# A change to a kernel

A Trainium2 kernel in raw Bass. Each change is traced through the code before it is run; then its result is given, and at the end why.

## The inputs

From the reference program:

~~~python
kernel_name = 'mk_conv_seq_d4_conv_nchw512_r4_c5c19c'
~~~

The reference program's inputs, by name, type and shape:

~~~text
x: float32 [2, 128, 16, 16]
L0_conv_norm_w: float32 [128]
L0_conv_norm_b: float32 [128]
L0_conv_qkv_w: float32 [384, 128]
L0_conv_qkv_b: float32 [384]
L0_conv_proj_w: float32 [128, 128]
L0_conv_proj_b: float32 [128]
L1_conv_wq: float32 [16, 128]
L1_conv_bq: float32 [16]
L1_conv_wk: float32 [16, 128]
L1_conv_bk: float32 [16]
L1_conv_wv: float32 [16, 128]
L1_conv_bv: float32 [16]
L1_conv_w_so: float32 [128, 16]
L1_conv_b_so: float32 [128]
L1_conv_wcq: float32 [128, 128]
L1_conv_bcq: float32 [128]
L1_conv_wck: float32 [128, 128]
L1_conv_bck: float32 [128]
L1_conv_wcv: float32 [128, 128]
L1_conv_bcv: float32 [128]
L1_conv_gamma: float32 [1]
L1_conv_beta: float32 [1]
L2_conv_gn_gamma: float32 [128]
L2_conv_gn_beta: float32 [128]
L2_conv_wq: float32 [128, 128]
L2_conv_bq: float32 [128]
L2_conv_wk: float32 [128, 128]
L2_conv_bk: float32 [128]
L2_conv_wv: float32 [128, 128]
L2_conv_bv: float32 [128]
L2_conv_wo: float32 [128, 128]
L2_conv_bo: float32 [128]
L3_conv_bias: float32 [128]
L3_conv_up_filter: float32 [12]
L3_conv_down_filter: float32 [12]
~~~

## The kernel

This version passes the check below. Parts that the changes do not touch are left out, as marked.

~~~python
from contextlib import ExitStack
import concourse.bass as bass
from concourse import mybir
F32 = mybir.dt.float32
F32R = mybir.dt.float32r
I32 = mybir.dt.int32
ALU = mybir.AluOpType
ACT = mybir.ActivationFunctionType
AX = mybir.AxisListType
C = 128
B = 2
S = 16
N = S * S
NT = N // 128
HEADS, HD = 8, 16
QUAD = 4
GROUPS = B * HEADS // QUAD
COMBOS = 4
IC = C // 8
TAPS = 12
BANDS = 8
PADROWS = 22
PADTOP = 3
EPS0, EPS2 = 1e-5, 1e-6
SLOPE, GAIN = 0.2, 2.0 ** 0.5
SCALE0 = HD ** -0.5
SCALE2 = C ** -0.5
RSQRT_SEED = 1597463007.0
COLS = ("norm_w norm_b qb kb vb pb gn_w gn_b bq bk bv bo bcv b_so gamma beta l3b "
        "q1b k1b q1b_lo k1b_lo q1_lo k1_lo").split()
COL = {name: i for i, name in enumerate(COLS)}
E_AVG, E_ID, E_ID32, E_SHIFT, E_COLS = 0, 128, 256, 288, 290
E_WIDTH = E_COLS + len(COLS)
A_PROJ, A_QK1, A_CQK, A_CV = 0, 128, 256, 512
A_WIDTH = 640
L_Q, L_K, L_V, L_O, L_UR, L_UC, L_DR, L_DC = 0, 128, 256, 384, 512, 516, 548, 556
L_WIDTH = L_DC + S
def build(nc, x_in, early_in, wqkv_in, mid_in, small_in, rows_in, late_in, out):
    with ExitStack() as ctx:
        def sb(name, shape, dt=F32):
            return ctx.enter_context(nc.sbuf_tensor(name, shape, dt))
        def sem(name):
            return ctx.enter_context(nc.semaphore(name))
        bank = [ctx.enter_context(nc.psum_tensor(f"bank{i}", [128, 512], F32)) for i in range(8)]
        PASS1, PASS2, UBANK, TBANK = bank[0:2], bank[4:7], bank[2:4], bank[7]
        K0, K1, K2, K3 = (bank[0], bank[4]), (bank[1], bank[5]), (bank[2], bank[3]), (bank[7], bank[6])
        x = sb("x", [C, B, N])
        early = sb("early", [128, E_WIDTH])
        wqkv = sb("wqkv", [C, 3 * C])
        mid = sb("mid", [C, A_WIDTH])
        small = sb("small", [IC, 2 * C + 1])
        rows = sb("rows", [128, 2 * C])
        late = sb("late", [128, L_WIDTH])
        avg, ident = early[:, E_AVG:E_AVG + 128], early[:, E_ID:E_ID + 128]
        def col(name, n=128):
            i = E_COLS + COL[name]
            return early[0:n, i:i + 1]
        split_sel = sb("split_sel", [C, 4, 4, 128], F32R)
        identr = sb("identr", [128, 128], F32R)
        shift_sel = sb("shift_sel", [128, 2, 128], F32R)
        wfold = sb("wfold", [C, 2, C])
        derived = sb("derived", [C, 8])
        PB, B1, BCV, BQ2, B2, T0, T1 = (derived[:, i:i + 1] for i in range(7))
        upm = sb("upm", [128, 4, 32])
        stat_raw = sb("stat_raw", [C, B, 6])
        stat = sb("stat", [C, B, 2])
        gstat = sb("gstat", [C, B, 2])
        gn = sb("gn", [C, 10, B])
        hn = sb("hn", [C, B, N])
        q_hi, q_lo = sb("q_hi", [C, B, N], F32R), sb("q_lo", [C, B, N], F32R)
        k_hi, k_lo = sb("k_hi", [C, B, N], F32R), sb("k_lo", [C, B, N], F32R)
        qs, ks = sb("qs", [128, 4, B, N], F32R), sb("ks", [128, 4, B, N], F32R)
        vt = sb("vt", [128, B, NT, HEADS, 32])
        negmax = sb("negmax", [128, 2, NT, 2, 2])
        nm = sb("nm", [128, 2, NT, 2, 64], F32R)
        nmt = sb("nmt", [128, 2, N], F32R)
        p0 = sb("p0", [128, 2, NT, 2, 2, N])
        us = sb("us", [128, B, 512])
        rsum = sb("rsum", [128, B, NT * HEADS])
        un = sb("un", [128, B, NT * HEADS, HD])
# ... lines 81 to 85 left out
        cqk = sb("cqk", [128, B, NT, 2 * C])
        v1t = sb("v1t", [128, B, NT, C])
        vc = sb("vc", [C, B, N])
        red1 = sb("red1", [128, B, 3, NT + 1])
        p1 = sb("p1", [128, B, NT, N])
        p1n = sb("p1n", [128, B, NT, N])
        p1t = sb("p1t", [128, B, NT, N])
        pc = sb("pc", [128, B, 2, C])
        pct = sb("pct", [128, B, C])
        x1b = sb("x1b", [C, B, N])
        x2 = sb("x2", [C, B, N])
        stat_raw2 = sb("stat_raw2", [C, B, 6])
        stat2 = sb("stat2", [C, B, 2])
        gstat2 = sb("gstat2", [C, B, 2])
        gn2 = sb("gn2", [C, B, 16])
        hn2 = sb("hn2", [C, B, N])
        q2, k2 = sb("q2", [C, B, N]), sb("k2", [C, B, N])
        v2t = sb("v2t", [128, B, NT, C])
        red2 = sb("red2", [128, B, 3, NT])
        p2 = sb("p2", [128, B, NT, N])
        p2n = sb("p2n", [128, B, NT, N])
        p2t = sb("p2t", [128, B, NT, N])
        x2b = sb("x2b", [C, B, N])
        xpad = sb("xpad", [C, B, PADROWS * S])
        xt = sb("xt", [128, B, BANDS, C])
        sloped = sb("sloped", [128, B, BANDS, C])
        z = sb("z", [128, B, BANDS, C])
        down = sb("down", [128, 128])
        y = sb("y", [C, B, N])
        s = {name: sem(name) for name in (
            "x_in early_in wqkv_in mid_in small_in rows_in late_in out_done "
            "sel_zero sel_made identr_made shift_made nm_zero vt_ones pad_zero xb_made x1b_made x2b_made "
            "dve_chain stat_made gavg_made hn_made q_made k_made v_made fold_made fold_saved derived_made "
            "q_hi_made k_hi_made q_lo_made k_lo_made vt_made tile_made tile_saved_act tile_saved_dve "
            "pass1_made max_made nm_made nmt_made nmt_saved pass2_made exp_made pv_made "
            "us_saved ut_made un_made unt_made oc_saved proj_made x1_made "
            "q1_made k1_made lo1_made qk1_saved cqk_made cqk_saved v1_made v1_saved "
            "s1_made max1_made exp1_made p1n_made p1t_made p1t_saved "
            "e_made maxe_made expe_made pc_made pct_made pct_saved o1_made x2_made "
            "stat2_made gavg2_made hn2_made q2_made k2_made v2_made q2_saved k2_saved v2_saved "
            "s2_made max2_made exp2_made p2n_made p2t_made p2t_saved o2_made x3_made "
            "xt_made xt_saved_act xt_saved_dve up_made sloped_made z_made upm_made down_saved "
            "y_made y_saved").split()}
        block = ctx.enter_context(nc.Block())
        @block.sync
        def _(sp):
            sp.dma_start(x[:, :, :], x_in.rearrange("b c n -> c b n")).then_inc(s["x_in"], 16)
            sp.dma_start(wqkv[:, :], wqkv_in).then_inc(s["wqkv_in"], 16)
            sp.dma_start(small[:, :], small_in).then_inc(s["small_in"], 16)
            sp.dma_start(late[:, :], late_in).then_inc(s["late_in"], 16)
            for b in range(B):
                sp.wait_ge(s["y_saved"], b + 1)
                sp.dma_start(out[b], y[:, b, :]).then_inc(s["out_done"], 16)
            sp.wait_ge(s["out_done"], 16 * B)
        @block.gpsimd
        def _(pool):
            pool.memset(split_sel[:, :, :, :].bitcast(F32), 0.0).then_inc(s["sel_zero"], 1)
            pool.memset(nm[:, :, :, :, :].bitcast(F32), 0.0).then_inc(s["nm_zero"], 1)
            pool.wait_ge(s["early_in"], 16)
            pool.wait_ge(s["sel_zero"], 1)
            pool.wait_ge(s["nm_zero"], 1)
            for p in range(4):
                block32 = early[32 * p:32 * p + 32, E_ID32:E_ID32 + 32].rearrange("p (h d) -> p h d", h=2)
                src = block32.unsqueeze(2).broadcast_to([32, 2, 2, HD])
                for kind, first, step in ((0, 0, 1), (1, 2, 1), (2, 0, 2), (3, 1, 2)):
                    dst = split_sel[32 * p:32 * p + 32, kind, p, :].rearrange(
                        "p (h r d) -> p h r d", h=2, r=COMBOS)[:, :, first:first + step + 1:step, :]
                    pool.tensor_copy(dst, src).then_inc(s["sel_made"], 1)
                pool.wait_ge(s["sel_made"], 4 * p + 4)
            pool.tensor_copy(identr[:, :], ident).then_inc(s["identr_made"], 1)
            pool.tensor_copy(shift_sel[:, :, :], early[:, E_SHIFT:E_SHIFT + 2].unsqueeze(2)
                             .broadcast_to([128, 2, 128])).then_inc(s["shift_made"], 1)
            pool.memset(vt[:, :, :, :, HD:32], 1.0).then_inc(s["vt_ones"], 1)
            pool.memset(xpad[:, :, :], 0.0).then_inc(s["pad_zero"], 1)
            pool.wait_ge(s["x_in"], 16)
            pool.wait_ge(s["derived_made"], 1)
            pool.tensor_scalar(xb[:, :, :], x[:, :, :], PB, None, ALU.add).then_inc(s["xb_made"], 1)
            for b in range(B):
                pool.wait_ge(s["x1_made"], b + 1)
                pool.tensor_scalar(x1b[:, b, :], x1[:, b, :], 2.0, B1, ALU.mult, ALU.add).then_inc(s["x1b_made"], 1)
            for b in range(B):
                pool.wait_ge(s["x2_made"], b + 1)
                pool.tensor_scalar(x2b[:, b, :], x2[:, b, :], B2, None, ALU.add).then_inc(s["x2b_made"], 1)
        @block.tensor
        def _(pe):
            def mm(o, lhsT, rhs, start=True, stop=True):
                return pe.matmul(o, lhsT, rhs, start=start, stop=stop, skip_group_check=True)
            def project0():
                pe.wait_ge(s["early_in"], 16)
                pe.wait_ge(s["stat_made"], 1)
                mm(TBANK[:, 0:2 * B], avg, stat[:, :, :].rearrange("p b k -> p (b k)")).then_inc(s["gavg_made"], 1)
                pe.wait_ge(s["wqkv_in"], 16)
                pe.wait_ge(s["hn_made"], B)
                flat = hn[:, :, :].rearrange("p b n -> p (b n)")
                mm(bank[0][:, :], wqkv[:, 0:C], flat).then_inc(s["q_made"], 1)
                mm(bank[1][:, :], wqkv[:, C:2 * C], flat).then_inc(s["k_made"], 1)
                for t in range(B * NT):
                    last = mm(bank[2][:, t * C:(t + 1) * C], flat[:, t * 128:(t + 1) * 128], wqkv[:, 2 * C:3 * C])
                last.then_inc(s["v_made"], 1)
            def fold():
                pe.wait_ge(s["mid_in"], 16)
                pe.wait_ge(s["small_in"], 16)
                pe.wait_ge(s["late_in"], 16)
                mm(bank[3][:, 0:C], small[:, 0:C], small[:, C:2 * C])
                mm(bank[3][:, C:2 * C], late[:, L_V:L_V + C], late[:, L_O:L_O + C])
                mm(bank[3][:, 256:257], mid[:, A_PROJ:A_PROJ + C], col("vb"))
                mm(bank[3][:, 257:258], small[:, C:2 * C], small[:, 2 * C:2 * C + 1])
                mm(bank[3][:, 258:259], late[:, L_O:L_O + C], col("bv")).then_inc(s["fold_made"], 1)
            def tile(i):
                p, kind = i // 2, 2 * (i % 2)
                hi, lo = (q_hi, q_lo) if kind == 0 else (k_hi, k_lo)
                if i == 0:
                    pe.wait_ge(s["sel_made"], 16)
                if i < 2:
                    pe.wait_ge(s["k_hi_made" if kind else "q_hi_made"], 1)
                if i >= 3:
                    before = i - 3
# ... lines 203 to 208 left out
                if i < 2:
                    pe.wait_ge(s["k_lo_made" if kind else "q_lo_made"], 1)
                mm(o[:, :], split_sel[:, kind + 1, p, :], lo[:, :, :].rearrange("p b n -> p (b n)"),
                   False, True).then_inc(s["tile_made"], 1)
            def pass1(G, u):
                b, g, nt, hh, n = G // 2, G % 2, u // 2, u % 2, 4 * G + u
# ... lines 215 to 236 left out
            def pass2(G, v):
                b, g, mt, hh, n = G // 2, G % 2, v // 2, v % 2, 4 * G + v
                if n >= 3:
                    pe.wait_ge(s["exp_made"], n - 2)
                r = slice(64 * hh, 64 * hh + 64)
                for pp in range(2):
                    mm(PASS2[n % 3][:, pp * N:(pp + 1) * N], ks[r, 2 * g + pp, b, mt * 128:(mt + 1) * 128],
                       qs[r, 2 * g + pp, b, :], pp == 0, False)
# ... lines 245 to 254 left out
            def values(G, mt):
# ... lines 256 to 259 left out
                if G == 2 and mt == 0:
                    pe.wait_ge(s["fold_saved"], 1)
                    pe.wait_ge(s["derived_made"], 1)
                pe.wait_ge(s["exp_made"], 4 * G + 2 * mt + 2)
                for j in range(QUAD):
# ... lines 265 to 267 left out
            def untangle(b):
                pe.wait_ge(s["us_saved"], b + 1)
                for nt in range(NT):
                    for g in range(2):
                        t = nt * 2 + g
                        last = pe.transpose(UBANK[b][:, t * 128:(t + 1) * 128],
                                            us[:, b, g * N + nt * 128:g * N + (nt + 1) * 128], ident)
                last.then_inc(s["ut_made"], 1)
            def heads_to_rows(b):
                pe.wait_ge(s["un_made"], b + 1)
                for nt in range(NT):
                    last = pe.transpose(UBANK[b][:, nt * 128:(nt + 1) * 128],
                                        un[:, b, nt * HEADS:(nt + 1) * HEADS, :].rearrange("p h d -> p (h d)"), ident)
                last.then_inc(s["unt_made"], 1)
            def project_out(b):
                pe.wait_ge(s["oc_saved"], b + 1)
                mm(UBANK[b][:, N:2 * N], mid[:, A_PROJ:A_PROJ + C], oc[:, b, :]).then_inc(s["proj_made"], 1)
            def queries1(b):
                pe.wait_ge(s["x1_made"], b + 1)
                if b == 0:
                    pe.wait_ge(s["max_made"], 4 * GROUPS)
                else:
                    pe.wait_ge(s["exp_made"], 4 * GROUPS)
                mm(K0[b][0:64, 0:N], mid[:, A_QK1:A_QK1 + 64], x1[:, b, :]).then_inc(s["q1_made"], 1)
                mm(K3[b][0:64, 0:N], mid[:, A_QK1 + 64:A_QK1 + 128], x1[:, b, :]).then_inc(s["k1_made"], 1)
            def channels1(b):
                for nt in range(NT):
                    last = mm(K1[b][:, nt * N:(nt + 1) * N], x1[:, b, nt * 128:(nt + 1) * 128],
                              mid[:, A_CQK:A_CQK + 2 * C])
                last.then_inc(s["cqk_made"], 1)
            def values1(b):
                pe.wait_ge(s["fold_saved"], 1)
                for nt in range(NT):
                    mm(K2[b][:, nt * 128:(nt + 1) * 128], x1[:, b, nt * 128:(nt + 1) * 128], wfold[:, 0, :])
                mm(K2[b][:, N:2 * N], mid[:, A_CV:A_CV + C], x1[:, b, :]).then_inc(s["v1_made"], 1)
            def scores1(b):
                pe.wait_ge(s["qk1_saved"], 2 * b + 2)
                for nt in range(NT):
                    last = mm(K0[b][:, nt * N:(nt + 1) * N], qk1[:, b, 0, nt * 128:(nt + 1) * 128], qk1[:, b, 1, :])
                last.then_inc(s["s1_made"], 1)
            def channel_scores1(b):
                pe.wait_ge(s["cqk_saved"], b + 1)
                for nt in range(NT):
                    last = mm(K3[b][:, 0:C], cqk[:, b, nt, 0:C], cqk[:, b, nt, C:2 * C], nt == 0, nt == NT - 1)
                last.then_inc(s["e_made"], 1)
            def turn_p1(b):
                for nt in range(NT):
                    pe.wait_ge(s["p1n_made"], NT * b + nt + 1)
                    for mt in range(NT):
                        last = pe.transpose(K1[b][:, mt * N + nt * 128:mt * N + (nt + 1) * 128],
                                            p1n[:, b, nt, mt * 128:(mt + 1) * 128], ident)
                last.then_inc(s["p1t_made"], 1)
            def turn_pc(b):
                pe.wait_ge(s["pc_made"], b + 1)
                pe.transpose(K3[b][:, 0:C], pc[:, b, 1, :], ident).then_inc(s["pct_made"], 1)
            def output1(b):
                pe.wait_ge(s["v1_saved"], b + 1)
                pe.wait_ge(s["pct_saved"], b + 1)
                mm(K2[b][:, 0:N], pct[:, b, :], vc[:, b, :], True, False)
                pe.wait_ge(s["p1t_saved"], b + 1)
                for mt in range(NT):
                    last = mm(K2[b][:, 0:N], v1t[:, b, mt, :], p1t[:, b, mt, :], False, mt == NT - 1)
                last.then_inc(s["o1_made"], 1)
            def average2(b):
                pe.wait_ge(s["stat2_made"], b + 1)
                mm(K2[b][:, 0:2], avg, stat2[:, b, :]).then_inc(s["gavg2_made"], 1)
            def project2(b):
                pe.wait_ge(s["hn2_made"], b + 1)
                mm(K0[b][:, 0:N], late[:, L_Q:L_Q + C], hn2[:, b, :]).then_inc(s["q2_made"], 1)
                mm(K1[b][:, 0:N], late[:, L_K:L_K + C], hn2[:, b, :]).then_inc(s["k2_made"], 1)
            def values2(b):
                for nt in range(NT):
                    last = mm(K3[b][:, nt * 128:(nt + 1) * 128], hn2[:, b, nt * 128:(nt + 1) * 128], wfold[:, 1, :])
                last.then_inc(s["v2_made"], 1)
            def scores2(b):
                pe.wait_ge(s["q2_saved"], b + 1)
                pe.wait_ge(s["k2_saved"], b + 1)
                for nt in range(NT):
                    last = mm(K2[b][:, nt * N:(nt + 1) * N], q2[:, b, nt * 128:(nt + 1) * 128], k2[:, b, :])
                last.then_inc(s["s2_made"], 1)
            def turn_p2(b):
                for nt in range(NT):
                    pe.wait_ge(s["p2n_made"], NT * b + nt + 1)
                    for mt in range(NT):
                        last = pe.transpose(K0[b][:, mt * N + nt * 128:mt * N + (nt + 1) * 128],
                                            p2n[:, b, nt, mt * 128:(mt + 1) * 128], ident)
                last.then_inc(s["p2t_made"], 1)
            def output2(b):
                pe.wait_ge(s["v2_saved"], b + 1)
                pe.wait_ge(s["p2t_saved"], b + 1)
                for mt in range(NT):
                    last = mm(K1[b][:, 0:N], v2t[:, b, mt, :], p2t[:, b, mt, :], mt == 0, mt == NT - 1)
                last.then_inc(s["o2_made"], 1)
            def windows3(b):
                pe.wait_ge(s["x3_made"], b + 1)
                for half, o in enumerate((K2[b], K3[b])):
                    for i in range(4):
                        t = 4 * half + i
                        last = pe.transpose(o[:, i * C:(i + 1) * C], xpad[:, b, 32 * t:32 * t + 128], ident)
                    last.then_inc(s["xt_made"], 1)
            def up3(b):
                for half, o in enumerate((K0[b], K1[b])):
                    if half == 0:
                        pe.wait_ge(s["upm_made"], 1)
                        pe.wait_ge(s["xt_saved_act"], b + 1)
                    else:
                        pe.wait_ge(s["xt_saved_dve"], b + 1)
                    mm(o[:, :], upm[:, :, :].rearrange("p y x -> p (y x)"),
                       xt[:, b, 4 * half:4 * half + 4, :].rearrange("p t c -> p (t c)")).then_inc(s["up_made"], 1)
            def down3(b):
                pe.wait_ge(s["down_saved"], 1)
                for t in range(BANDS):
                    if t % 4 == 0:
                        pe.wait_ge(s["z_made"], 2 * b + t // 4 + 1)
                    last = mm(K2[b][:, 32 * t:32 * t + 128], z[:, b, t, :], down[:, :], t == 0, t == BANDS - 1)
                last.then_inc(s["y_made"], 1)
# ... lines 384 to 459 left out
        def _(act):
            act.dma_start(early[:, :], early_in).then_inc(s["early_in"], 16)
            act.dma_start(mid[:, :], mid_in).then_inc(s["mid_in"], 16)
            act.dma_start(rows[:, :], rows_in.partition_broadcast(128)).then_inc(s["rows_in"], 16)
            def halves0():
                act.wait_ge(s["early_in"], 16)
                act.wait_ge(s["q_made"], 1)
                act.activation(q_hi[:, :, :].rearrange("p b n -> p (b n)"), bank[0][:, :], ACT.Identity,
                               bias=col("qb")).then_inc(s["q_hi_made"], 1)
                act.wait_ge(s["k_made"], 1)
                act.activation(k_hi[:, :, :].rearrange("p b n -> p (b n)"), bank[1][:, :], ACT.Identity,
                               bias=col("kb")).then_inc(s["k_hi_made"], 1)
                act.wait_ge(s["v_made"], 1)
                act.activation(vt[:, :, :, :, 0:HD].rearrange("p b t h d -> p (b t h) d"),
                               bank[2][:, :].rearrange("p (h d) -> p h d", d=HD), ACT.Copy).then_inc(s["vt_made"], 1)
            def save_tile(i):
                act.wait_ge(s["tile_made"], i + 1)
                dst = (ks if i % 2 else qs)[:, i // 2, :, :].rearrange("p b n -> p (b n)")
                act.activation(dst, PASS2[i % 3][:, :], ACT.Copy).then_inc(s["tile_saved_act"], 1)
            def save_fold():
                act.wait_ge(s["fold_made"], 1)
                act.activation(wfold[:, :, :].rearrange("p k c -> p (k c)"), bank[3][:, 0:2 * C],
                               ACT.Copy).then_inc(s["fold_saved"], 1)
            def save_shift(G):
                act.wait_ge(s["nmt_made"], G + 1)
                if G >= 2:
                    act.wait_ge(s["pass2_made"], 4 * (G - 1))
                act.activation(nmt[:, G % 2, :], TBANK[:, 0:N], ACT.Copy).then_inc(s["nmt_saved"], 1)
            def exp0(G, v):
                act.wait_ge(s["pass2_made"], 4 * G + v + 1)
                if G >= 2:
                    act.wait_ge(s["pv_made"], 2 * (G - 2) + v // 2 + 1)
                act.activation(p0[:, G % 2, v // 2, v % 2, :, :].rearrange("p a n -> p (a n)"),
                               PASS2[(4 * G + v) % 3][:, :], ACT.Exp, scale=SCALE0).then_inc(s["exp_made"], 1)
            def save_oc(b):
                act.wait_ge(s["unt_made"], b + 1)
                act.activation(oc[:, b, :], UBANK[b][:, 0:N], ACT.Copy).then_inc(s["oc_saved"], 1)
            def lows1(b):
                act.wait_ge(s["q1_made"], b + 1)
                act.activation(lo1[:, b, 0, :], K0[b][0:64, 0:N], ACT.Identity, bias=col("q1b_lo", 64),
                               scale=col("q1_lo", 64)).then_inc(s["lo1_made"], 1)
                act.wait_ge(s["k1_made"], b + 1)
                act.activation(lo1[:, b, 1, :], K3[b][0:64, 0:N], ACT.Identity, bias=col("k1b_lo", 64),
                               scale=col("k1_lo", 64)).then_inc(s["lo1_made"], 1)
            def save_v1(b):
                act.wait_ge(s["v1_made"], b + 1)
                act.wait_ge(s["derived_made"], 1)
                act.activation(v1t[:, b, :, :].rearrange("p t c -> p (t c)"), K2[b][:, 0:N], ACT.Copy)
                act.activation(vc[:, b, :], K2[b][:, N:2 * N], ACT.Identity, bias=BCV,
                               scale=col("beta")).then_inc(s["v1_saved"], 1)
            def exp1(b):
                act.wait_ge(s["max1_made"], b + 1)
                for nt in range(NT):
                    act.activation(p1[:, b, nt, :], K0[b][:, nt * N:(nt + 1) * N], ACT.Exp,
                                   bias=red1[:, b, 0, nt:nt + 1],
                                   accum_out=red1[:, b, 1, nt:nt + 1]).then_inc(s["exp1_made"], 1)
            def exp_channels1(b):
                act.wait_ge(s["maxe_made"], b + 1)
                act.activation(pc[:, b, 0, :], K3[b][:, 0:C], ACT.Exp, bias=red1[:, b, 0, NT:NT + 1],
                               accum_out=red1[:, b, 1, NT:NT + 1]).then_inc(s["expe_made"], 1)
            def save_pct(b):
                act.wait_ge(s["pct_made"], b + 1)
                act.activation(pct[:, b, :], K3[b][:, 0:C], ACT.Copy).then_inc(s["pct_saved"], 1)
            def save_p1t(b):
                act.wait_ge(s["p1t_made"], b + 1)
                act.activation(p1t[:, b, :, :].rearrange("p t n -> p (t n)"), K1[b][:, :],
                               ACT.Copy).then_inc(s["p1t_saved"], 1)
            def save_q2(b):
                act.wait_ge(s["q2_made"], b + 1)
                act.activation(q2[:, b, :], K0[b][:, 0:N], ACT.Identity, bias=BQ2,
                               scale=SCALE2).then_inc(s["q2_saved"], 1)
            def save_v2(b):
                act.wait_ge(s["v2_made"], b + 1)
                act.activation(v2t[:, b, :, :].rearrange("p t c -> p (t c)"), K3[b][:, 0:N],
                               ACT.Copy).then_inc(s["v2_saved"], 1)
            def exp2(b):
                act.wait_ge(s["max2_made"], b + 1)
                for nt in range(NT):
                    act.activation(p2[:, b, nt, :], K2[b][:, nt * N:(nt + 1) * N], ACT.Exp,
                                   bias=red2[:, b, 0, nt:nt + 1],
                                   accum_out=red2[:, b, 1, nt:nt + 1]).then_inc(s["exp2_made"], 1)
            def save_p2t(b):
                act.wait_ge(s["p2t_made"], b + 1)
                act.activation(p2t[:, b, :, :].rearrange("p t n -> p (t n)"), K0[b][:, :],
                               ACT.Copy).then_inc(s["p2t_saved"], 1)
            def save_windows(b):
                act.wait_ge(s["xt_made"], 2 * b + 1)
                act.activation(xt[:, b, 0:4, :].rearrange("p t c -> p (t c)"), K2[b][:, :],
                               ACT.Copy).then_inc(s["xt_saved_act"], 1)
            def slope3(b):
                for half, o in enumerate((K0[b], K1[b])):
                    act.wait_ge(s["up_made"], 2 * b + half + 1)
                    act.activation(sloped[:, b, 4 * half:4 * half + 4, :].rearrange("p t c -> p (t c)"), o[:, :],
                                   ACT.Copy, scale=SLOPE * GAIN).then_inc(s["sloped_made"], 1)
# ... lines 554 to 579 left out
            exp2(0)
            save_q2(1)
            save_p2t(0)
            save_v2(1)
            exp2(1)
            save_windows(0)
            save_p2t(1)
            slope3(0)
            save_windows(1)
            slope3(1)
        @block.vector
        def _(dve):
            done = [0]
            def then(instruction):
                done[0] += 1
                instruction.then_inc(s["dve_chain"], 1)
                dve.wait_ge(s["dve_chain"], done[0])
            def group_norm(gs, eps, w, bias, t, n):
                mean, square = gs[:, :, 0], gs[:, :, 1]
                then(dve.tensor_tensor(t[0], mean, mean, ALU.mult))
                then(dve.scalar_tensor_tensor(out=t[1], in0=square, scalar=eps, in1=t[0],
                                              op0=ALU.add, op1=ALU.subtract))
                then(dve.tensor_scalar(t[2].bitcast(I32), t[1].bitcast(I32), 1, None, ALU.logical_shift_right))
                dve.tensor_scalar(t[3], t[1], -0.5, None, ALU.mult)
                then(dve.tensor_scalar(t[4].bitcast(I32), t[2].bitcast(I32), -1.0, RSQRT_SEED, ALU.mult, ALU.add))
                r = t[4]
                for i in range(3):
                    then(dve.tensor_tensor(t[5], r, r, ALU.mult))
                    then(dve.tensor_tensor(t[6], t[5], t[3], ALU.mult))
                    nxt = t[7] if i % 2 == 0 else t[4]
                    then(dve.scalar_tensor_tensor(out=nxt, in0=t[6], scalar=1.5, in1=r, op0=ALU.add, op1=ALU.mult))
                    r = nxt
                then(dve.tensor_scalar(t[8], r, w, None, ALU.mult))
                then(dve.tensor_tensor(t[5], mean, t[8], ALU.mult))
                then(dve.tensor_scalar(t[9], t[5], -1.0, bias, ALU.mult, ALU.add))
            def norm0():
                dve.wait_ge(s["x_in"], 16)
                for b in range(B):
                    last = dve.bn_stats(stat_raw[:, b, :], x[:, b, :])
                then(last)
                for b in range(B):
                    last = dve.bn_aggr(stat[:, b, :], stat_raw[:, b, :])
                then(last)
                for b in range(B):
                    last = dve.scalar_tensor_tensor(out=stat[:, b, 1:2], in0=stat[:, b, 0:1], scalar=stat[:, b, 0:1],
                                                    in1=stat[:, b, 1:2], op0=ALU.mult, op1=ALU.add)
                last.then_inc(s["stat_made"], 1)
                dve.wait_ge(s["gavg_made"], 1)
                then(dve.tensor_copy(gstat[:, :, :].rearrange("p b k -> p (b k)"), TBANK[:, 0:2 * B]))
                dve.wait_ge(s["early_in"], 16)
                group_norm(gstat, EPS0, col("norm_w"), col("norm_b"), [gn[:, i, :] for i in range(10)], B)
                for b in range(B):
                    dve.tensor_scalar(hn[:, b, :], x[:, b, :], gn[:, 8, b:b + 1], gn[:, 9, b:b + 1],
                                      ALU.mult, ALU.add).then_inc(s["hn_made"], 1)
            def lows0():
                for hi, lo, name, o, ready, made in ((q_hi, q_lo, "qb", bank[0], "q_hi_made", "q_lo_made"),
                                                     (k_hi, k_lo, "kb", bank[1], "k_hi_made", "k_lo_made")):
                    dve.wait_ge(s[ready], 1)
                    dve.scalar_tensor_tensor(out=lo[:, :, :].rearrange("p b n -> p (b n)"), in0=o[:, :],
                                             scalar=col(name), in1=hi[:, :, :].rearrange("p b n -> p (b n)").bitcast(F32),
                                             op0=ALU.add, op1=ALU.subtract).then_inc(s[made], 1)
            def save_tile(i):
                dve.wait_ge(s["tile_made"], i + 1)
                dst = (ks if i % 2 else qs)[:, i // 2, :, :].rearrange("p b n -> p (b n)")
                dve.tensor_copy(dst, PASS2[i % 3][:, :]).then_inc(s["tile_saved_dve"], 1)
            def derive():
                dve.wait_ge(s["fold_saved"], 1)
                dve.tensor_tensor(PB, bank[3][:, 256:257], col("pb"), ALU.add)
                dve.tensor_tensor(T1, bank[3][:, 258:259], col("bo"), ALU.add)
                dve.tensor_tensor(BCV, col("bcv"), col("beta"), ALU.mult)
                dve.tensor_scalar(BQ2, col("bq"), SCALE2, None, ALU.mult)
                then(dve.tensor_tensor(T0, bank[3][:, 257:258], col("b_so"), ALU.add))
                dve.tensor_tensor(B1, T0, col("gamma"), ALU.mult)
                dve.tensor_tensor(B2, T1, col("l3b"), ALU.add).then_inc(s["derived_made"], 1)
            def filters():
                dve.scalar_tensor_tensor(out=upm[:, :, :], in0=late[:, L_UR:L_UR + 4].unsqueeze(2).broadcast_to([128, 4, 32]),
                                         scalar=4.0, in1=late[:, L_UC:L_UC + 32].unsqueeze(1).broadcast_to([128, 4, 32]),
                                         op0=ALU.mult, op1=ALU.mult).then_inc(s["upm_made"], 1)
                dve.tensor_tensor(down[:, :].rearrange("p (y x) -> p y x", y=8),
                                  late[:, L_DR:L_DR + 8].unsqueeze(2).broadcast_to([128, 8, S]),
                                  late[:, L_DC:L_DC + S].unsqueeze(1).broadcast_to([128, 8, S]),
                                  ALU.mult).then_inc(s["down_saved"], 1)
            def maxima(G, u):
                nt, hh, n = u // 2, u % 2, 4 * G + u
                dve.wait_ge(s["pass1_made"], n + 1)
                dve.tensor_reduce(negmax[:, G % 2, nt, hh, :], PASS1[hh][:, :].rearrange("p (a m) -> p a m", a=2),
                                  AX.X, ALU.max, negate=True).then_inc(s["max_made"], 1)
            def halve_maxima(G):
                if G == 0:
# ... lines 669 to 680 left out
            def save_u(b):
                dve.wait_ge(s["pv_made"], 4 * b + 4)
                dve.tensor_copy(us[:, b, :], UBANK[b][:, :]).then_inc(s["us_saved"], 1)
            def divide(b):
                dve.wait_ge(s["ut_made"], b + 1)
                u = UBANK[b][:, :].rearrange("p (h d) -> p h d", d=32)
                then(dve.reciprocal(rsum[:, b, :], u[:, :, HD]))
                dve.tensor_tensor(un[:, b, :, :], u[:, :, 0:HD],
                                  rsum[:, b, :].unsqueeze(2).broadcast_to([128, NT * HEADS, HD]),
                                  ALU.mult).then_inc(s["un_made"], 1)
            def add_x(b):
                dve.wait_ge(s["xb_made"], 1)
                dve.wait_ge(s["proj_made"], b + 1)
                dve.tensor_tensor(x1[:, b, :], UBANK[b][:, N:2 * N], xb[:, b, :], ALU.add).then_inc(s["x1_made"], 1)
            def split1(b):
                for k, (o, name) in enumerate(((K0[b], "q1b"), (K3[b], "k1b"))):
                    dve.wait_ge(s["lo1_made"], 2 * b + k + 1)
                    dve.scalar_tensor_tensor(out=qk1[:, b, k, :], in0=o[0:64, 0:N], scalar=col(name, 64),
                                             in1=lo1[:, b, k, :].bitcast(F32), op0=ALU.add,
                                             op1=ALU.subtract).then_inc(s["qk1_saved"], 1)
            def save_cqk(b):
                dve.wait_ge(s["rows_in"], 16)
                dve.wait_ge(s["cqk_made"], b + 1)
                dve.tensor_tensor(cqk[:, b, :, :], K1[b][:, :].rearrange("p (t c) -> p t c", t=NT),
                                  rows[:, :].unsqueeze(1).broadcast_to([128, NT, 2 * C]),
                                  ALU.add).then_inc(s["cqk_saved"], 1)
            def max1(b):
                dve.wait_ge(s["s1_made"], b + 1)
                dve.tensor_reduce(red1[:, b, 0, 0:NT], K0[b][:, :].rearrange("p (t m) -> p t m", t=NT), AX.X, ALU.max,
                                  negate=True).then_inc(s["max1_made"], 1)
            def max_channels1(b):
                dve.wait_ge(s["e_made"], b + 1)
                dve.tensor_reduce(red1[:, b, 0, NT:NT + 1], K3[b][:, 0:C], AX.X, ALU.max,
                                  negate=True).then_inc(s["maxe_made"], 1)
            def divide1(b):
                for nt in range(NT):
                    dve.wait_ge(s["exp1_made"], NT * b + nt + 1)
                    then(dve.reciprocal(red1[:, b, 2, nt:nt + 1], red1[:, b, 1, nt:nt + 1]))
                    dve.tensor_scalar(p1n[:, b, nt, :], p1[:, b, nt, :], red1[:, b, 2, nt:nt + 1], col("gamma"),
                                      ALU.mult, ALU.mult).then_inc(s["p1n_made"], 1)
            def divide_channels1(b):
                dve.wait_ge(s["expe_made"], b + 1)
                then(dve.reciprocal(red1[:, b, 2, NT:NT + 1], red1[:, b, 1, NT:NT + 1]))
                dve.tensor_scalar(pc[:, b, 1, :], pc[:, b, 0, :], red1[:, b, 2, NT:NT + 1], None,
                                  ALU.mult).then_inc(s["pc_made"], 1)
            def add_x1(b):
                dve.wait_ge(s["x1b_made"], b + 1)
                dve.wait_ge(s["o1_made"], b + 1)
                dve.tensor_tensor(x2[:, b, :], K2[b][:, 0:N], x1b[:, b, :], ALU.add).then_inc(s["x2_made"], 1)
                dve.wait_ge(s["x2_made"], b + 1)
            def stats2(b):
                then(dve.bn_stats(stat_raw2[:, b, :], x2[:, b, :]))
                then(dve.bn_aggr(stat2[:, b, :], stat_raw2[:, b, :]))
                dve.scalar_tensor_tensor(out=stat2[:, b, 1:2], in0=stat2[:, b, 0:1], scalar=stat2[:, b, 0:1],
                                         in1=stat2[:, b, 1:2], op0=ALU.mult, op1=ALU.add).then_inc(s["stat2_made"], 1)
            def norm2(b):
                dve.wait_ge(s["gavg2_made"], b + 1)
                then(dve.tensor_copy(gstat2[:, b, :], K2[b][:, 0:2]))
                t = [gn2[:, b, i:i + 1] for i in range(10)]
                group_norm(gstat2[:, b:b + 1, :], EPS2, col("gn_w"), col("gn_b"), t, 1)
                dve.tensor_scalar(hn2[:, b, :], x2[:, b, :], t[8], t[9], ALU.mult, ALU.add).then_inc(s["hn2_made"], 1)
            def save_k2(b):
                dve.wait_ge(s["k2_made"], b + 1)
                dve.tensor_scalar(k2[:, b, :], K1[b][:, 0:N], col("bk"), None, ALU.add).then_inc(s["k2_saved"], 1)
            def max2(b):
                dve.wait_ge(s["s2_made"], b + 1)
                dve.tensor_reduce(red2[:, b, 0, :], K2[b][:, :].rearrange("p (t m) -> p t m", t=NT), AX.X, ALU.max,
                                  negate=True).then_inc(s["max2_made"], 1)
            def divide2(b):
                for nt in range(NT):
                    dve.wait_ge(s["exp2_made"], NT * b + nt + 1)
                    then(dve.reciprocal(red2[:, b, 2, nt:nt + 1], red2[:, b, 1, nt:nt + 1]))
                    dve.tensor_scalar(p2n[:, b, nt, :], p2[:, b, nt, :], red2[:, b, 2, nt:nt + 1], None,
                                      ALU.mult).then_inc(s["p2n_made"], 1)
            def add_x2(b):
                dve.wait_ge(s["pad_zero"], 1)
                dve.wait_ge(s["x2b_made"], b + 1)
                dve.wait_ge(s["o2_made"], b + 1)
                dve.tensor_tensor(xpad[:, b, PADTOP * S:PADTOP * S + N], K1[b][:, 0:N], x2b[:, b, :],
                                  ALU.add).then_inc(s["x3_made"], 1)
            def save_windows(b):
                dve.wait_ge(s["xt_made"], 2 * b + 2)
                dve.tensor_copy(xt[:, b, 4:8, :].rearrange("p t c -> p (t c)"), K3[b][:, :]).then_inc(s["xt_saved_dve"], 1)
            def relu3(b):
                for half, o in enumerate((K0[b], K1[b])):
                    dve.wait_ge(s["sloped_made"], 2 * b + half + 1)
                    dve.scalar_tensor_tensor(out=z[:, b, 4 * half:4 * half + 4, :].rearrange("p t c -> p (t c)"),
                                             in0=o[:, :], scalar=GAIN,
                                             in1=sloped[:, b, 4 * half:4 * half + 4, :].rearrange("p t c -> p (t c)"),
                                             op0=ALU.mult, op1=ALU.max).then_inc(s["z_made"], 1)
            def save_y(b):
                dve.wait_ge(s["y_made"], b + 1)
                dve.tensor_copy(y[:, b, :], K2[b][:, PADTOP * S:PADTOP * S + N]).then_inc(s["y_saved"], 1)
            norm0()
            lows0()
# ... lines 776 to 827 left out
def toeplitz(f, offset, rows, row_step, cols, col_step):
    import numpy as np
    at = offset + row_step * np.arange(rows)[:, None] + col_step * np.arange(cols)[None, :]
    padded = np.concatenate([f, np.zeros(1, f.dtype)])
    return padded[np.where((at >= 0) & (at < len(f)), at, len(f))]
def kernel(**inputs):
# ... lines 834 to 837 left out
    def constant(shape):
        return np.zeros(shape, np.float32)
    cols = constant((128, len(COLS)))
    def put(name, v, rows=slice(0, 128)):
        cols[rows, COL[name]] = v
    put("norm_w", a["L0_conv_norm_w"])
    put("norm_b", a["L0_conv_norm_b"])
    for i, name in enumerate(("qb", "kb", "vb")):
        put(name, a["L0_conv_qkv_b"][i * C:(i + 1) * C])
    put("pb", a["L0_conv_proj_b"])
    put("gn_w", a["L2_conv_gn_gamma"])
    put("gn_b", a["L2_conv_gn_beta"])
    for name in ("bq", "bk", "bv", "bo"):
        put(name, a["L2_conv_" + name])
    put("bcv", a["L1_conv_bcv"])
    put("b_so", a["L1_conv_b_so"])
    put("gamma", a["L1_conv_gamma"][0])
    put("beta", a["L1_conv_beta"][0])
    put("l3b", a["L3_conv_bias"])
    for r in range(COMBOS):
        rows = slice(r * IC, (r + 1) * IC)
        put("q1b", a["L1_conv_bq"], rows)
        put("k1b", a["L1_conv_bk"], rows)
        if r >= 2:
            put("q1b_lo", a["L1_conv_bq"], rows)
            put("q1_lo", 1.0, rows)
        if r % 2:
            put("k1b_lo", a["L1_conv_bk"], rows)
            put("k1_lo", 1.0, rows)
    early = constant((128, E_WIDTH))
    channel = np.arange(128)
    early[:, E_AVG:E_AVG + 128] = (channel[:, None] // 4 == channel[None, :] // 4) * 0.25
    early[:, E_ID:E_ID + 128] = np.eye(128)
    early[:, E_ID32:E_ID32 + 32] = channel[:, None] % 32 == np.arange(32)[None, :]
    for pp in range(2):
        early[:, E_SHIFT + pp] = (channel % 64 == pp) | (channel % 64 == pp + 2)
    early[:, E_COLS:] = cols
    mid = np.concatenate([a["L0_conv_proj_w"].T] + [a["L1_conv_wq"].T] * COMBOS + [a["L1_conv_wk"].T] * COMBOS
                         + [a["L1_conv_wcq"].T, a["L1_conv_wck"].T, a["L1_conv_wcv"].T], 1)
# ... lines 877 to 880 left out
    up_cols = np.tile(toeplitz(up, 5, S, -2, 32, 1), (8, 1))
    dn_rows = np.repeat(toeplitz(dn, 0, 4, -1, 8, 2), 32, 0)
    dn_cols = np.tile(toeplitz(dn, 6, 32, -1, S, 2), (4, 1))
# ... lines 884 to 891 left out
    args = [nc.dram_tensor(f"in_{n}", v.shape, F32, kind="ExternalInput").ap() for n, v in arrays.items()]
    out = nc.dram_tensor("out", (B, C, N), F32, kind="ExternalOutput").ap()
# ... lines 894 to 897 left out
~~~

## The check

Each version is built for the chip and then run in the instruction-level simulator with its race detector on. The run must end, and the outputs must be finite and agree with the reference within bounds. A version can fail by a data race, a semaphore race, a deadlock, NaN or inf, wrong values, a read of memory that it has not written, or a refusal by the build. The simulator fills memory that was never written with NaN and refuses most reads of bytes that still belong to an earlier tile.

## Change 1, to the kernel above

~~~diff
--- before.py
+++ after.py
@@ -22,12 +22,13 @@
 PADROWS = 22
 PADTOP = 3
 EPS0, EPS2 = 1e-5, 1e-6
+WARM_FIRST, WARM_SECOND = 3, 5
 SLOPE, GAIN = 0.2, 2.0 ** 0.5
 SCALE0 = HD ** -0.5
 SCALE2 = C ** -0.5
-RSQRT_SEED = 1597463007.0
+RSQRT_SEED, RSQRT_FIRST, RSQRT_GAIN = 1595932665.0, 2.38924456, 0.703952253
 COLS = ("norm_w norm_b qb kb vb pb gn_w gn_b bq bk bv bo bcv b_so gamma beta l3b "
-        "q1b k1b q1b_lo k1b_lo q1_lo k1_lo").split()
+        "q1b k1b q1b_lo k1b_lo q1_lo k1_lo eps0 eps2").split()
 COL = {name: i for i, name in enumerate(COLS)}
 E_AVG, E_ID, E_ID32, E_SHIFT, E_COLS = 0, 128, 256, 288, 290
 E_WIDTH = E_COLS + len(COLS)
@@ -63,9 +64,8 @@
         PB, B1, BCV, BQ2, B2, T0, T1 = (derived[:, i:i + 1] for i in range(7))
         upm = sb("upm", [128, 4, 32])
         stat_raw = sb("stat_raw", [C, B, 6])
-        stat = sb("stat", [C, B, 2])
-        gstat = sb("gstat", [C, B, 2])
-        gn = sb("gn", [C, 10, B])
+        stat = sb("stat", [C, B, 4])
+        gn = sb("gn", [C, 8, B])
         hn = sb("hn", [C, B, N])
         q_hi, q_lo = sb("q_hi", [C, B, N], F32R), sb("q_lo", [C, B, N], F32R)
         k_hi, k_lo = sb("k_hi", [C, B, N], F32R), sb("k_lo", [C, B, N], F32R)
@@ -95,9 +95,8 @@
         x1b = sb("x1b", [C, B, N])
         x2 = sb("x2", [C, B, N])
         stat_raw2 = sb("stat_raw2", [C, B, 6])
-        stat2 = sb("stat2", [C, B, 2])
-        gstat2 = sb("gstat2", [C, B, 2])
-        gn2 = sb("gn2", [C, B, 16])
+        stat2 = sb("stat2", [C, B, 4])
+        gn2 = sb("gn2", [C, B, 8])
         hn2 = sb("hn2", [C, B, N])
         q2, k2 = sb("q2", [C, B, N]), sb("k2", [C, B, N])
         v2t = sb("v2t", [128, B, NT, C])
@@ -115,14 +114,14 @@
         s = {name: sem(name) for name in (
             "x_in early_in wqkv_in mid_in small_in rows_in late_in out_done "
             "sel_zero sel_made identr_made shift_made nm_zero vt_ones pad_zero xb_made x1b_made x2b_made "
-            "dve_chain stat_made gavg_made hn_made q_made k_made v_made fold_made fold_saved derived_made "
+            "dve_chain dve_square stat_made gavg_made hn_made q_made k_made v_made fold_made fold_saved derived_made "
             "q_hi_made k_hi_made q_lo_made k_lo_made vt_made tile_made tile_saved_act tile_saved_dve "
             "pass1_made max_made nm_made nmt_made nmt_saved pass2_made exp_made pv_made "
             "us_saved ut_made un_made unt_made oc_saved proj_made x1_made "
             "q1_made k1_made lo1_made qk1_saved cqk_made cqk_saved v1_made v1_saved "
             "s1_made max1_made exp1_made p1n_made p1t_made p1t_saved "
             "e_made maxe_made expe_made pc_made pct_made pct_saved o1_made x2_made "
-            "stat2_made gavg2_made hn2_made q2_made k2_made v2_made q2_saved k2_saved v2_saved "
+            "hn2_made q2_made k2_made v2_made q2_saved k2_saved v2_saved "
             "s2_made max2_made exp2_made p2n_made p2t_made p2t_saved o2_made x3_made "
             "xt_made xt_saved_act xt_saved_dve up_made sloped_made z_made upm_made down_saved "
             "y_made y_saved").split()}
@@ -170,10 +169,19 @@
         def _(pe):
             def mm(o, lhsT, rhs, start=True, stop=True):
                 return pe.matmul(o, lhsT, rhs, start=start, stop=stop, skip_group_check=True)
+            def average(o, st, eps, n):
+                pe.wait_ge(s["stat_made"], n)
+                mm(o[:, 0:3], avg, st, True, False)
+                mm(o[:, 2:3], avg, eps, False, True).then_inc(s["gavg_made"], 1)
+            def warm(n):
+                for _ in range(n):
+                    mm(bank[3][:, 0:256], ident, early[:, 0:256])
             def project0():
                 pe.wait_ge(s["early_in"], 16)
-                pe.wait_ge(s["stat_made"], 1)
-                mm(TBANK[:, 0:2 * B], avg, stat[:, :, :].rearrange("p b k -> p (b k)")).then_inc(s["gavg_made"], 1)
+                warm(WARM_FIRST)
+                for b in range(B):
+                    average(TBANK[:, 3 * b:3 * b + 3], stat[:, b, 0:3], col("eps0"), b + 1)
+                warm(WARM_SECOND)
                 pe.wait_ge(s["wqkv_in"], 16)
                 pe.wait_ge(s["hn_made"], B)
                 flat = hn[:, :, :].rearrange("p b n -> p (b n)")
@@ -329,8 +337,7 @@
                     last = mm(K2[b][:, 0:N], v1t[:, b, mt, :], p1t[:, b, mt, :], False, mt == NT - 1)
                 last.then_inc(s["o1_made"], 1)
             def average2(b):
-                pe.wait_ge(s["stat2_made"], b + 1)
-                mm(K2[b][:, 0:2], avg, stat2[:, b, :]).then_inc(s["gavg2_made"], 1)
+                average(K2[b], stat2[:, b, 0:3], col("eps2"), B + b + 1)
             def project2(b):
                 pe.wait_ge(s["hn2_made"], b + 1)
                 mm(K0[b][:, 0:N], late[:, L_Q:L_Q + C], hn2[:, b, :]).then_inc(s["q2_made"], 1)
@@ -589,48 +596,44 @@
             slope3(1)
         @block.vector
         def _(dve):
-            done = [0]
+            done, squares = [0], [0]
             def then(instruction):
                 done[0] += 1
                 instruction.then_inc(s["dve_chain"], 1)
                 dve.wait_ge(s["dve_chain"], done[0])
-            def group_norm(gs, eps, w, bias, t, n):
-                mean, square = gs[:, :, 0], gs[:, :, 1]
-                then(dve.tensor_tensor(t[0], mean, mean, ALU.mult))
-                then(dve.scalar_tensor_tensor(out=t[1], in0=square, scalar=eps, in1=t[0],
-                                              op0=ALU.add, op1=ALU.subtract))
-                then(dve.tensor_scalar(t[2].bitcast(I32), t[1].bitcast(I32), 1, None, ALU.logical_shift_right))
-                dve.tensor_scalar(t[3], t[1], -0.5, None, ALU.mult)
-                then(dve.tensor_scalar(t[4].bitcast(I32), t[2].bitcast(I32), -1.0, RSQRT_SEED, ALU.mult, ALU.add))
-                r = t[4]
-                for i in range(3):
-                    then(dve.tensor_tensor(t[5], r, r, ALU.mult))
-                    then(dve.tensor_tensor(t[6], t[5], t[3], ALU.mult))
-                    nxt = t[7] if i % 2 == 0 else t[4]
-                    then(dve.scalar_tensor_tensor(out=nxt, in0=t[6], scalar=1.5, in1=r, op0=ALU.add, op1=ALU.mult))
-                    r = nxt
-                then(dve.tensor_scalar(t[8], r, w, None, ALU.mult))
-                then(dve.tensor_tensor(t[5], mean, t[8], ALU.mult))
-                then(dve.tensor_scalar(t[9], t[5], -1.0, bias, ALU.mult, ALU.add))
+            def group_norm(mean, minus_mean, square, w, bias, t):
+                then(dve.tensor_scalar(t[0], mean, minus_mean, square, ALU.mult, ALU.add))
+                then(dve.tensor_scalar(t[1].bitcast(I32), t[0].bitcast(I32), -0.5, RSQRT_SEED, ALU.mult, ALU.add))
+                dve.tensor_scalar(t[2], t[0], -0.5 * RSQRT_GAIN ** 2, None, ALU.mult)
+                then(dve.scalar_tensor_tensor(out=t[3], in0=t[1], scalar=t[1], in1=t[0], op0=ALU.mult, op1=ALU.mult))
+                then(dve.scalar_tensor_tensor(out=t[4], in0=t[3], scalar=RSQRT_FIRST, in1=t[1],
+                                              op0=ALU.subtract, op1=ALU.mult))
+                then(dve.scalar_tensor_tensor(out=t[3], in0=t[4], scalar=t[4], in1=t[2], op0=ALU.mult, op1=ALU.mult))
+                then(dve.scalar_tensor_tensor(out=t[5], in0=t[3], scalar=1.5, in1=t[4], op0=ALU.add, op1=ALU.mult))
+                then(dve.tensor_scalar(t[6], t[5], w, -RSQRT_GAIN, ALU.mult, ALU.mult))
+                then(dve.tensor_scalar(t[7], minus_mean, t[6], bias, ALU.mult, ALU.add))
+            def mean_square(st):
+                dve.tensor_scalar(st[:, 2:3], st[:, 0:1], st[:, 0:1], st[:, 1:2],
+                                  ALU.mult, ALU.add).then_inc(s["dve_square"], 1)
+                squares[0] += 1
+                dve.wait_ge(s["dve_square"], squares[0])
+                dve.tensor_scalar(st[:, 1:2], st[:, 0:1], -1.0, None, ALU.mult).then_inc(s["stat_made"], 1)
             def norm0():
                 dve.wait_ge(s["x_in"], 16)
                 for b in range(B):
                     last = dve.bn_stats(stat_raw[:, b, :], x[:, b, :])
                 then(last)
                 for b in range(B):
-                    last = dve.bn_aggr(stat[:, b, :], stat_raw[:, b, :])
+                    last = dve.bn_aggr(stat[:, b, 0:2], stat_raw[:, b, :])
                 then(last)
                 for b in range(B):
-                    last = dve.scalar_tensor_tensor(out=stat[:, b, 1:2], in0=stat[:, b, 0:1], scalar=stat[:, b, 0:1],
-                                                    in1=stat[:, b, 1:2], op0=ALU.mult, op1=ALU.add)
-                last.then_inc(s["stat_made"], 1)
-                dve.wait_ge(s["gavg_made"], 1)
-                then(dve.tensor_copy(gstat[:, :, :].rearrange("p b k -> p (b k)"), TBANK[:, 0:2 * B]))
-                dve.wait_ge(s["early_in"], 16)
-                group_norm(gstat, EPS0, col("norm_w"), col("norm_b"), [gn[:, i, :] for i in range(10)], B)
+                    mean_square(stat[:, b, :])
                 for b in range(B):
-                    dve.tensor_scalar(hn[:, b, :], x[:, b, :], gn[:, 8, b:b + 1], gn[:, 9, b:b + 1],
-                                      ALU.mult, ALU.add).then_inc(s["hn_made"], 1)
+                    dve.wait_ge(s["gavg_made"], b + 1)
+                    t = [gn[:, i, b:b + 1] for i in range(8)]
+                    g = TBANK[:, 3 * b:3 * b + 3]
+                    group_norm(g[:, 0:1], g[:, 1:2], g[:, 2:3], col("norm_w"), col("norm_b"), t)
+                    dve.tensor_scalar(hn[:, b, :], x[:, b, :], t[6], t[7], ALU.mult, ALU.add).then_inc(s["hn_made"], 1)
             def lows0():
                 for hi, lo, name, o, ready, made in ((q_hi, q_lo, "qb", bank[0], "q_hi_made", "q_lo_made"),
                                                      (k_hi, k_lo, "kb", bank[1], "k_hi_made", "k_lo_made")):
@@ -730,15 +733,13 @@
                 dve.wait_ge(s["x2_made"], b + 1)
             def stats2(b):
                 then(dve.bn_stats(stat_raw2[:, b, :], x2[:, b, :]))
-                then(dve.bn_aggr(stat2[:, b, :], stat_raw2[:, b, :]))
-                dve.scalar_tensor_tensor(out=stat2[:, b, 1:2], in0=stat2[:, b, 0:1], scalar=stat2[:, b, 0:1],
-                                         in1=stat2[:, b, 1:2], op0=ALU.mult, op1=ALU.add).then_inc(s["stat2_made"], 1)
+                then(dve.bn_aggr(stat2[:, b, 0:2], stat_raw2[:, b, :]))
+                mean_square(stat2[:, b, :])
             def norm2(b):
-                dve.wait_ge(s["gavg2_made"], b + 1)
-                then(dve.tensor_copy(gstat2[:, b, :], K2[b][:, 0:2]))
-                t = [gn2[:, b, i:i + 1] for i in range(10)]
-                group_norm(gstat2[:, b:b + 1, :], EPS2, col("gn_w"), col("gn_b"), t, 1)
-                dve.tensor_scalar(hn2[:, b, :], x2[:, b, :], t[8], t[9], ALU.mult, ALU.add).then_inc(s["hn2_made"], 1)
+                dve.wait_ge(s["gavg_made"], B + b + 1)
+                t = [gn2[:, b, i:i + 1] for i in range(8)]
+                group_norm(K2[b][:, 0:1], K2[b][:, 1:2], K2[b][:, 2:3], col("gn_w"), col("gn_b"), t)
+                dve.tensor_scalar(hn2[:, b, :], x2[:, b, :], t[6], t[7], ALU.mult, ALU.add).then_inc(s["hn2_made"], 1)
             def save_k2(b):
                 dve.wait_ge(s["k2_made"], b + 1)
                 dve.tensor_scalar(k2[:, b, :], K1[b][:, 0:N], col("bk"), None, ALU.add).then_inc(s["k2_saved"], 1)
@@ -854,6 +855,8 @@
     put("gamma", a["L1_conv_gamma"][0])
     put("beta", a["L1_conv_beta"][0])
     put("l3b", a["L3_conv_bias"])
+    put("eps0", EPS0)
+    put("eps2", EPS2)
     for r in range(COMBOS):
         rows = slice(r * IC, (r + 1) * IC)
         put("q1b", a["L1_conv_bq"], rows)
~~~

### Trace

1. Hunks in diff order.
- Constants: `WARM_FIRST, WARM_SECOND = 3, 5`; a new `RSQRT_SEED`, `RSQRT_FIRST`, `RSQRT_GAIN`; two more columns, `eps0 eps2`, at the end of `COLS`.
- Buffers: `stat` goes to [C, B, 4] and `gn` to [C, 8, B]; `gstat` goes away.
- Buffers: `stat2` goes to [C, B, 4] and `gn2` to [C, B, 8]; `gstat2` goes away.
- Semaphores: `dve_square` is added; `stat2_made` and `gavg2_made` are removed.
- TensorE: `average` (two matmuls, three columns), `warm` (bank[3] columns 0:256), and `project0`, which averages per batch into TBANK columns 0:3 and 3:6.
- TensorE: `average2` uses `average` on `K2[b]` with `n = B + b + 1`.
- VectorE: new `group_norm`, new `mean_square`, `norm0` per batch reading TBANK directly.
- VectorE: `stats2` and `norm2` likewise, reading `K2[b]` directly.
- Host: `put("eps0", EPS0)` and `put("eps2", EPS2)`.

2. Columns and space. `E_WIDTH` is computed from `len(COLS)`, so it goes from 313 to 315. The host array has the shape `(128, len(COLS))` and is placed with `early[:, E_COLS:] = cols`, so both new columns are written before `early_in` completes. SBUF changes by a few tens of bytes per partition, so no sum is needed.

3. Is the arithmetic of the averages right? `mean_square` writes st[2] = mean*mean + var, then waits `dve_square`, then overwrites st[1] with -mean. The wait closes the read of the old st[1]. With `avg` holding 0.25 for groups of four, the first matmul gives (m, -m, E[x²]). The second, with start False on column 2, adds 4 * 0.25 * eps. The first matmul's start clears the bank's bits and sets those of columns 0:3, so column 2 accumulates. For batch 1 the start on columns 3:6 clears the bits of columns 0:3, but group 0 is already complete and its data stays. The values hold.

4. Is the reciprocal root right? t0 = m*(-m) + E[x²] + eps, which is the variance plus eps. t1 = seed - bits/2. t3 = t1²·t0, and t4 = (t3 - 2.38924456)·t1, which is -y1/G with G = 0.703952253. t2 = -0.5·G²·t0, so the next t3 is -0.5·t0·y1². t5 = (1.5 - 0.5·t0·y1²)·(-y1/G) = -y2/G. t6 = t5·w·(-G) = w·y2. t7 = (-m)·t6 + bias. Signs and gains cancel. A tuned first step followed by a Newton step leaves an error near 1e-6. The unawaited `t[2]` is followed by awaited VectorE instructions before it is read, and the Trainium skill calls VectorE's queue strict FIFO, with one intervening op removing the stale read.

5. Are the operands legal? In `group_norm` the first instruction has `mean` as its tensor input in PSUM and `minus_mean`, `square` as pointer scalars in PSUM. The Trainium skill's PSUM page allows one PSUM tensor input and does not count pointer scalars. Both scalars are fp32. The last instruction has one PSUM input and scalars in SBUF. All operands start at partition 0.

6. Semaphore counts. `stat_made`: 1 and 2 from `norm0`, 3 and 4 from `stats2`; `average` waits on 1, 2, 3, 4. `gavg_made`: 1, 2 from `project0`, then 3, 4; VectorE waits on `b + 1` and `B + b + 1`. Only one engine increments each. VectorE lost its own `early_in` wait in `norm0`, but `gavg_made` is incremented only after TensorE passed `pe.wait_ge(s["early_in"], 16)`, so `col("norm_w")` is covered. No cycle: VectorE makes both `stat_made` increments before it waits on `gavg_made`.

7. Does `warm` meet anybody? It reads `early[:, 0:256]` after `early_in` and writes bank[3]. The printed readers of bank[3], `save_fold` and `derive`, wait for `fold_made` or `fold_saved`, which follow on the same TensorE queue. The later fold starts with start True. Nothing else uses bank[3] this early in the printed lines.

8. TBANK in `norm0`, by hand. VectorE runs `mean_square` for b = 0 (`stat_made` 1) and b = 1 (`stat_made` 2), then:
`dve.wait_ge(s["gavg_made"], b + 1)` with b = 0, value 1, and then reads `TBANK[:, 0:1]`, `TBANK[:, 1:2]`, `TBANK[:, 2:3]`.
TensorE runs `average(TBANK[:, 0:3], ..., 1)`, which sets `gavg_made` to 1. It then does `pe.wait_ge(s["stat_made"], 2)` and the two matmuls into `TBANK[:, 3:6]`, ending with `gavg_made` 2.
What orders the second pair of matmuls against the VectorE reads for b = 0? `stat_made` 2 is incremented before VectorE's reads, so it does not hold TensorE back until after them. `gavg_made` 1 comes from the matmul before the second pair, so it does not hold VectorE back until the second pair is done. No other wait stands between them.

9. Do the differing columns save it? Columns 0:3 and 3:6 are disjoint bytes, but both lie in bank[7] over all 128 partitions, hence the same bank and the same four quadrants. The Trainium skill's PSUM page says that a TensorE write and a VectorE read on one bank × quadrant at the same time are a collision even at disjoint columns, and that guarding has to be by bank. In the old code a single matmul filled all four columns before the only `gavg_made`, so no TensorE write into this bank was open during the read.

10. How near are they in time? The increment of `stat_made` to 2 releases TensorE's matmuls; on VectorE the same instruction is directly followed by the wait for `gavg_made` 1. If that is already met, VectorE's first TBANK read starts just as the matmuls for b = 1 write. If TensorE is late because of `early_in` or the three warm matmuls, `gavg_made` 1 releases VectorE exactly as TensorE goes on to b = 1, with `stat_made` already 2. Both orders put the accesses side by side. The `minus_mean` read for t7 comes much later, but it too has no wait on `gavg_made` 2.

11. Does the same happen in `norm2`? `K2[0]` is bank[2] and `K2[1]` is bank[3], so the two averages use separate banks. `scores2(b)` writes `K2[b]` next, after `q2_saved`, which descends from `hn2_made`; that follows all reads by `group_norm`. This place closes. The left-out lines (tile, shift, values) touch TBANK only after `hn_made` 2 on the TensorE queue, and cannot add an order within `norm0`.

12. Weighing. Values, counts, operands and initialisation hold. The one open pair is TensorE's batch 1 average writing bank[7] against VectorE's batch 0 `group_norm` reading it, met very early in the run and ordered by nothing. The expected failure is a PSUM bank conflict reported as a data race.

Verdict before the run: it fails with a data race (chance of passing: 10 in 100).

### Result

The version failed with a data race.

~~~text
PsumBankConflict: PSUM bank conflict (core 0): DVE READ(bank7) and the earlier PE WRITE(bank7) both use PSUM bank 7, partitions 0-31, and nothing orders them: the earlier instruction is PE instruction #7 and engine DVE is only synchronized with PE instructions through #5.
Prior Instruction I-114 :  PE Matmult out=[dt.float32@bank7_set+5:[[512, 128], [1, 1]]] in=[dt.float32@early_set+313:[[315, 128], [1, 1]], dt.float32@early_set:[[315, 128], [1, 128]]] start_tensor_calc=False stop_tensor_calc=True tile_size=(128, 128) tile_position=(0, 0)  update:S[gavg_made]++1
Current Instruction I-688 : DVE TensorScalarPtr wait:S[gavg_made]>=1 out=[dt.float32@gn_set:[[16, 128], [1, 1]]] in=[dt.float32@bank7_set:[[512, 128], [1, 1]], dt.float32@bank7_set+1:[[512, 128], [1, 1]], dt.float32@bank7_set+2:[[512, 128], [1, 1]]] op0=AluOpType.mult reverse0=False op1=AluOpType.add reverse1=False apply_transpose=False is_tensor_scalar_addr=False is_scalar_tensor_tensor=False is_tensor_tensor_scan=False negate_second_output=False  update:S[dve_chain]++1
~~~

## Trying a fix

Step 8 found it: the message's PE #7 is batch 1's second `average` matmul, updating `gavg_made` from `early` column 313 into bank7+5; DVE's I-688 reads bank7+0 to +2 after `gavg_made` >= 1, covering PE only through #5. The read needs the count `B`.

~~~diff
--- before.py
+++ after.py
@@ -630,5 +630,5 @@
                     mean_square(stat[:, b, :])
                 for b in range(B):
-                    dve.wait_ge(s["gavg_made"], b + 1)
+                    dve.wait_ge(s["gavg_made"], B)
                     t = [gn[:, i, b:b + 1] for i in range(8)]
                     g = TBANK[:, 3 * b:3 * b + 3]
~~~

With `gavg_made` at 2, all four matmuls into bank 7 precede VectorE's first read of it. There is no new cycle: both `stat_made` increments come before this wait. Increments 3 and 4 follow on the same engine, so no count is disturbed. `norm2` uses separate banks and keeps its wait. What remains is the unproved seed and gain arithmetic and the left-out call order; both look sound. Chance of passing: 90 in 100.

The patched version passed the check.

The run confirms that the wait for `B` ends the conflict; the patched version was not run on a chip. The patch cures the fault: VectorE's first read of bank 7 now follows both averages. It gives up the overlap of batch 0's `group_norm` with batch 1's average. No printed line needs the same repair, since `norm2` reads a separate bank per batch. The forecast's worry about call order rests on left-out lines.

## Why change 1 failed

The deciding rule is in the PSUM page that step 9 cites: accesses by two engines to one bank × quadrant must be ordered, whatever the columns. Before the change, one matmul filled `TBANK[:, 0:2 * B]`, and its single increment covered all of TensorE's writes there. The page reports error 1004 and wrong read data when such accesses overlap, so a run on a chip can go wrong too (not run).

The trace in hindsight. The trace's verdict was right. Steps 8 and 9 decided it.

One sentence of step 7 is false in two details. It says "The printed readers of bank[3], `save_fold` and `derive`". Bank 3 is also `UBANK[1]` and `K2[1]`, so `save_u`, `divide`, `save_oc`, `add_x` and others read it, all much later. `fold_saved` is raised by ScalarE after `fold_made`, not on the TensorE queue; the order that the step needs still holds.

Step 11's words on the tile, shift and values lines rest on left-out lines.

The patched version keeps the change's arithmetic untouched, so its pass supports, for the simulator, the accumulation, the reciprocal root and the operands.

To carry over. When one matmul into a PSUM bank is split into several with an increment each, check that each access by another engine to the same bank and quadrant is ordered, before or after, against every one of those writes, not only against the one that fills its own columns.
